# Expert mixing: second-layer bias split between GpSimd and VectorE, and the per-group interleaving of the expert phase

A Trainium2 kernel in raw Bass, reviewed for correctness before it was run.

## The reference

~~~python
import numpy as np
import jax
import jax.numpy as jnp
def _softmax(x, axis=-1):
    return jax.nn.softmax(x, axis=axis)
def _gelu(x):
    return jax.nn.gelu(x, approximate=True)
def _silu(x):
    return jax.nn.silu(x)
def _sigmoid(x):
    return jax.nn.sigmoid(x)
def _layernorm(x, axis=-1, eps=1e-05):
    m = jnp.mean(x, axis=axis, keepdims=True)
    v = jnp.var(x, axis=axis, keepdims=True)
    return (x - m) / jnp.sqrt(v + eps)
def _scatter_add(tgt, idx, src, axis=0):
    return tgt.at[idx].add(src)
def _segment_sum(src, seg, n):
    return jax.ops.segment_sum(src, seg, n)
kernel_name = 'mk_sandwich_d1_jaxref_r8_afd374'
def setup_inputs(seed: int=0):
    np.random.seed(seed)
    _w = jnp.asarray
    def _L0_attn_setup():
        import jax, jax.numpy as jnp
        import numpy as np
        D_MODEL = 128
        D_INNER = 256
        N_HEADS = 8
        HEAD_DIM = D_INNER // N_HEADS
        D_STATE = 64
        CHUNK = 64
        D_CONV = 4
        EPS = float(np.finfo(np.float32).eps)
        PROJ_OUT = 2 * D_INNER + 2 * N_HEADS * D_STATE + N_HEADS
        def rmsnorm(x, w):
            return x * jax.lax.rsqrt(jnp.mean(x * x, axis=-1, keepdims=True) + EPS) * w
        def ssd_scan(x, dt, B_in, C_in, A_log):
            Bz, S, H, P = x.shape
            N = B_in.shape[-1]
            nc = S // CHUNK
            A = -jnp.exp(A_log)
            resh = lambda t: jnp.moveaxis(t.reshape((Bz, nc, CHUNK) + t.shape[2:]), 1, 0)
            xs = (resh(x), resh(dt), resh(B_in), resh(C_in))
            mask = jnp.tril(jnp.ones((CHUNK, CHUNK), bool))
            h0 = jnp.zeros((Bz, H, P, N), jnp.float32)
            def step(h, inp):
                x_c, dt_c, B_c, C_c = inp
                lcs = jnp.cumsum(dt_c * A, axis=1)
                lcsT = jnp.transpose(lcs, (0, 2, 1))
                diff = lcsT[:, :, :, None] - lcsT[:, :, None, :]
                M = jnp.exp(jnp.where(mask, diff, -jnp.inf))
                G = jnp.einsum('blhn,bihn->bhli', C_c, B_c)
                intra = jnp.einsum('bhli,bihp->blhp', M * G, x_c)
                inter = jnp.einsum('blh,blhn,bhpn->blhp', jnp.exp(lcs), C_c, h)
                total_decay = jnp.exp(lcsT[:, :, -1])
                h_new = total_decay[:, :, None, None] * h + jnp.einsum('bhl,blhp,blhn->bhpn', M[:, :, -1, :], x_c, B_c)
                return (h_new, intra + inter)
            _, ys = jax.lax.scan(step, h0, xs)
            return jnp.moveaxis(ys, 0, 1).reshape(Bz, S, H, P)
        key = jax.random.key(seed)
        ks = jax.random.split(key, 8)
        hidden = jax.random.normal(ks[0], (2, 512, D_MODEL), jnp.float32)
        w_in_proj = 0.02 * jax.random.normal(ks[1], (D_MODEL, PROJ_OUT), jnp.float32)
        conv_w = 0.2 * jax.random.normal(ks[2], (D_INNER, 1, D_CONV), jnp.float32)
        conv_b = jnp.zeros((D_INNER,), jnp.float32)
        w_dt = 0.02 * jax.random.normal(ks[3], (N_HEADS, D_INNER), jnp.float32)
        b_dt = 0.02 * jax.random.normal(ks[4], (D_INNER,), jnp.float32)
        A_log = jax.random.uniform(ks[5], (N_HEADS,), jnp.float32, np.log(0.001), np.log(0.1))
        D = jnp.ones((N_HEADS,), jnp.float32)
        w_out_proj = 0.02 * jax.random.normal(ks[6], (D_INNER, D_MODEL), jnp.float32)
        return {'hidden': hidden, 'w_norm_in': jnp.ones((D_MODEL,), jnp.float32), 'w_in_proj': w_in_proj, 'conv_w': conv_w, 'conv_b': conv_b, 'w_dt': w_dt, 'b_dt': b_dt, 'A_log': A_log, 'D': D, 'w_norm_out': jnp.ones((D_INNER,), jnp.float32), 'w_out_proj': w_out_proj}
    _L0_attn_in = _L0_attn_setup()
    def _L0_ffn_setup():
        import jax, jax.numpy as jnp
        import numpy as np
        E = 8
        D = 128
        H = 256
        TOP_K = 2
        key = jax.random.key(seed)
        k_x, k_g, k_w1, k_w2 = jax.random.split(key, 4)
        B, S = (4, 256)
        inp = {'input': jax.random.normal(k_x, (B, S, D), dtype=jnp.float32), 'Wg': jax.random.normal(k_g, (D, E), dtype=jnp.float32) * 0.02, 'W1': jax.random.normal(k_w1, (E, D, H), dtype=jnp.float32) * 0.02, 'b1': jnp.zeros((E, H), dtype=jnp.float32), 'W2': jax.random.normal(k_w2, (E, H, D), dtype=jnp.float32) * 0.02, 'b2': jnp.zeros((E, D), dtype=jnp.float32)}
        return inp
    _L0_ffn_in = _L0_ffn_setup()
    _d = {'L0_attn_hidden': _L0_attn_in['hidden'], 'L0_attn_w_norm_in': _L0_attn_in['w_norm_in'], 'L0_attn_w_in_proj': _L0_attn_in['w_in_proj'], 'L0_attn_conv_w': _L0_attn_in['conv_w'], 'L0_attn_conv_b': _L0_attn_in['conv_b'], 'L0_attn_w_dt': _L0_attn_in['w_dt'], 'L0_attn_b_dt': _L0_attn_in['b_dt'], 'L0_attn_A_log': _L0_attn_in['A_log'], 'L0_attn_D': _L0_attn_in['D'], 'L0_attn_w_norm_out': _L0_attn_in['w_norm_out'], 'L0_attn_w_out_proj': _L0_attn_in['w_out_proj'], 'L0_ffn_Wg': _L0_ffn_in['Wg'], 'L0_ffn_W1': _L0_ffn_in['W1'], 'L0_ffn_b1': _L0_ffn_in['b1'], 'L0_ffn_W2': _L0_ffn_in['W2'], 'L0_ffn_b2': _L0_ffn_in['b2']}
    _x0 = _d['L0_attn_hidden']
    _d['L0_attn_hidden'] = jax.random.normal(jax.random.fold_in(jax.random.key(seed), 1), (8, 1024, 128), dtype=_x0.dtype)
    del _x0
    return _d
def reference(L0_attn_hidden, L0_attn_w_norm_in, L0_attn_w_in_proj, L0_attn_conv_w, L0_attn_conv_b, L0_attn_w_dt, L0_attn_b_dt, L0_attn_A_log, L0_attn_D, L0_attn_w_norm_out, L0_attn_w_out_proj, L0_ffn_Wg, L0_ffn_W1, L0_ffn_b1, L0_ffn_W2, L0_ffn_b2):
    def _L0_attn_ref(hidden, w_norm_in, w_in_proj, conv_w, conv_b, w_dt, b_dt, A_log, D, w_norm_out, w_out_proj):
        import jax, jax.numpy as jnp
        import numpy as np
        D_MODEL = 128
        D_INNER = 256
        N_HEADS = 8
        HEAD_DIM = D_INNER // N_HEADS
        D_STATE = 64
        CHUNK = 64
        D_CONV = 4
        EPS = float(np.finfo(np.float32).eps)
        PROJ_OUT = 2 * D_INNER + 2 * N_HEADS * D_STATE + N_HEADS
        def rmsnorm(x, w):
            return x * jax.lax.rsqrt(jnp.mean(x * x, axis=-1, keepdims=True) + EPS) * w
        def ssd_scan(x, dt, B_in, C_in, A_log):
            Bz, S, H, P = x.shape
            N = B_in.shape[-1]
            nc = S // CHUNK
            A = -jnp.exp(A_log)
            resh = lambda t: jnp.moveaxis(t.reshape((Bz, nc, CHUNK) + t.shape[2:]), 1, 0)
            xs = (resh(x), resh(dt), resh(B_in), resh(C_in))
            mask = jnp.tril(jnp.ones((CHUNK, CHUNK), bool))
            h0 = jnp.zeros((Bz, H, P, N), jnp.float32)
            def step(h, inp):
                x_c, dt_c, B_c, C_c = inp
                lcs = jnp.cumsum(dt_c * A, axis=1)
                lcsT = jnp.transpose(lcs, (0, 2, 1))
                diff = lcsT[:, :, :, None] - lcsT[:, :, None, :]
                M = jnp.exp(jnp.where(mask, diff, -jnp.inf))
                G = jnp.einsum('blhn,bihn->bhli', C_c, B_c)
                intra = jnp.einsum('bhli,bihp->blhp', M * G, x_c)
                inter = jnp.einsum('blh,blhn,bhpn->blhp', jnp.exp(lcs), C_c, h)
                total_decay = jnp.exp(lcsT[:, :, -1])
                h_new = total_decay[:, :, None, None] * h + jnp.einsum('bhl,blhp,blhn->bhpn', M[:, :, -1, :], x_c, B_c)
                return (h_new, intra + inter)
            _, ys = jax.lax.scan(step, h0, xs)
            return jnp.moveaxis(ys, 0, 1).reshape(Bz, S, H, P)
        Bz, S, _ = hidden.shape
        residual = hidden
        h = rmsnorm(hidden, w_norm_in)
        proj = h @ w_in_proj
        o1, o2 = (D_INNER, 2 * D_INNER)
        o3 = o2 + N_HEADS * D_STATE
        o4 = o3 + N_HEADS * D_STATE
        z = proj[..., :o1]
        x = proj[..., o1:o2]
        B_flat = proj[..., o2:o3]
        C_flat = proj[..., o3:o4]
        dt_raw = proj[..., o4:]
        xt = jnp.transpose(x, (0, 2, 1))
        xc = jax.lax.conv_general_dilated(xt, conv_w, (1,), [(D_CONV - 1, 0)], dimension_numbers=('NCH', 'OIH', 'NCH'), feature_group_count=D_INNER) + conv_b[None, :, None]
        x = jax.nn.silu(jnp.transpose(xc, (0, 2, 1)))
        dt = jax.nn.softplus(dt_raw @ w_dt + b_dt)
        dt_h = dt.reshape(Bz, S, N_HEADS, HEAD_DIM).mean(-1)
        B_ssm = B_flat.reshape(Bz, S, N_HEADS, D_STATE)
        C_ssm = C_flat.reshape(Bz, S, N_HEADS, D_STATE)
        x_h = x.reshape(Bz, S, N_HEADS, HEAD_DIM)
        y = ssd_scan(x_h, dt_h, B_ssm, C_ssm, A_log)
        y = y + x_h * D[None, None, :, None]
        y = y.reshape(Bz, S, D_INNER)
        y = y * jax.nn.silu(z)
        y = rmsnorm(y, w_norm_out)
        return residual + y @ w_out_proj
    def _L0_ffn_ref(input, Wg, W1, b1, W2, b2):
        import jax, jax.numpy as jnp
        import numpy as np
        E = 8
        D = 128
        H = 256
        TOP_K = 2
        logits = jnp.einsum('bsd,de->bse', input, Wg)
        probs = jax.nn.softmax(logits, axis=-1)
        top_vals, top_idx = jax.lax.top_k(probs, TOP_K)
        top_vals = top_vals / jnp.sum(top_vals, axis=-1, keepdims=True)
        onehot = jax.nn.one_hot(top_idx, E, dtype=input.dtype)
        mask = jnp.sum(onehot, axis=2)
        scores = jnp.sum(onehot * top_vals[..., None], axis=2)
        xm = input[None] * jnp.moveaxis(mask, -1, 0)[..., None]
        h = jnp.einsum('ebsd,edh->ebsh', xm, W1) + b1[:, None, None, :]
        h = jax.nn.relu(h)
        y = jnp.einsum('ebsh,ehd->ebsd', h, W2) + b2[:, None, None, :]
        out = jnp.sum(y * jnp.moveaxis(scores, -1, 0)[..., None], axis=0)
        return out
    x = L0_attn_hidden
    x = x + _layernorm(_L0_attn_ref(_layernorm(x, axis=-1), L0_attn_w_norm_in, L0_attn_w_in_proj, L0_attn_conv_w, L0_attn_conv_b, L0_attn_w_dt, L0_attn_b_dt, L0_attn_A_log, L0_attn_D, L0_attn_w_norm_out, L0_attn_w_out_proj), axis=-1)
    x = x + _layernorm(_L0_ffn_ref(_layernorm(x, axis=-1), L0_ffn_Wg, L0_ffn_W1, L0_ffn_b1, L0_ffn_W2, L0_ffn_b2), axis=-1)
    return x
_drawn_inputs = setup_inputs
def setup_inputs(seed=0):
    import zlib
    import numpy as np
    out = dict(_drawn_inputs(seed))
    spreads = {'L0_attn_w_norm_in': (1.0, 0.2),
     'L0_attn_conv_b': (0.0, 0.1),
     'L0_attn_D': (1.0, 0.2),
     'L0_attn_w_norm_out': (1.0, 0.2),
     'L0_ffn_b1': (0.0, 0.1),
     'L0_ffn_b2': (0.0, 0.1)}
    factors = {'L0_attn_w_dt': 64.0, 'L0_attn_b_dt': 41.261}
    for name, (base, spread) in spreads.items():
        noise = np.random.default_rng([zlib.crc32(name.encode()), seed]).standard_normal(out[name].shape)
        drawn = base * np.exp(spread * noise) if base else spread * noise
        out[name] = jnp.asarray(drawn.astype(out[name].dtype))
    for name, factor in factors.items():
        out[name] = (out[name] * factor).astype(out[name].dtype)
    return out
~~~

## The kernel before

This version passed the check below.

Parts that the change does not touch are left out, as marked.

~~~python
from contextlib import ExitStack
import numpy as np
import concourse.bass as bass
from concourse import mybir
ALU = mybir.AluOpType
ACT = mybir.ActivationFunctionType
F32 = mybir.dt.float32
F32R = mybir.dt.float32r
BF16 = mybir.dt.bfloat16
AX = mybir.AxisListType.X
P = 128
BATCH, SEQ, D = 8, 1024, 128
TOK = BATCH * SEQ
TILES = TOK // P
TG = 4
GT = TG * P
GROUPS = TOK // GT
GB = SEQ // GT
DI, NH, HD, NS, KC = 256, 8, 32, 64, 4
NP = NH // 2
HH = NH // 2
SLOTS = 4
NB = DI // P
O_X, O_B, O_C, O_DT = DI, 2 * DI, 2 * DI + NH * NS, 2 * DI + 2 * NH * NS
PROJ = O_DT + NH
WCOLS = O_DT + DI
LN_EPS = 1e-5
RMS_EPS = float(np.finfo(np.float32).eps)
NE, FH = 8, 256
FB = FH // P
PARTS = 3
class Signal:
    def __init__(self, nc, name, per):
        self.sem, self.per = nc.alloc_semaphore(name), per
    def of(self, idx, k=None):
        return idx * self.per + (self.per if k is None else k)
def due(idx):
    return not isinstance(idx, int) or idx >= 0
def apart(eng, idx):
    if not isinstance(idx, int):
# ... lines 41 to 43 left out
def build(nc, hidden, w_norm_in, w_in, conv_w, conv_b, w_dt, b_dt, a_log, d_skip, w_norm_out, w_out,
          wg, w1, b1, w2, b2, out):
    xall = nc.alloc_sbuf_tensor("xall", [P, TILES, D], F32)
    banks = [nc.alloc_psum_tensor(f"bank{i}", [P, 512], F32) for i in range(8)]
# ... lines 48 to 73 left out
def static(a, n):
    return slice(a, a + n)
def dynamic(a, n):
    return bass.ds(a, n)
def col(i, w=P):
    return slice(i * w, (i + 1) * w)
def attention(nc, buffers, xall, banks, hidden, w_norm_in, w_in, conv_w, conv_b, w_dt, b_dt, a_log,
              d_skip, w_norm_out, w_out):
    def keep(name, shape, dt=F32):
        return nc.alloc_sbuf_tensor(name, shape, dt)
    def sb(name, shape, dt=F32):
        return buffers.enter_context(nc.sbuf_tensor(name, shape, dt))
    def sig(name, per=1):
        return Signal(nc, name, per)
    PE, DVE, SE, PL = nc.tensor, nc.vector, nc.scalar, nc.gpsimd
    ident = keep("ident", [P, P])
# ... lines 90 to 159 left out
    loaded0 = nc.alloc_semaphore("x_first_group_loaded")
    loaded_second = nc.alloc_semaphore("x_second_group_loaded")
    loaded1 = nc.alloc_semaphore("x_other_groups_loaded")
    w_loaded = nc.alloc_semaphore("projection_loaded")
    v_loaded = nc.alloc_semaphore("other_weights_loaded")
# ... lines 165 to 218 left out
    def fr_uses(f, g):
# ... lines 220 to 224 left out
        for n, (key, s, k) in enumerate(products):
            if g is not None and n % SLOTS == SLOTS // 2:
                seq.append((("xtr", n // SLOTS), xtok_ready, g * TG + n // SLOTS, 1))
            seq.append(((key,), s, f, k) if f is not None else None)
        return seq
    FRONT = [["h", "dt0", "dt1", "x0"], ["x1", "b0", "b1", "b2"], ["b3", "c0", "c1", "a"], ["c2", "c3", "z0", "z1"]]
    BLOCK = {"dt0": O_DT, "dt1": O_DT + P, "x0": O_X, "x1": O_X + P, "z0": 0, "z1": P}
    BLOCK.update({f"b{j}": O_B + j * P for j in range(NP)})
    BLOCK.update({f"c{j}": O_C + j * P for j in range(NP)})
    FR_INDEX = {k: n for n, k in enumerate(sum(FRONT, []))}
    class Front:
# ... lines 236 to 238 left out
        def bank(self, *key):
            return banks[self.at[key] % 2]
        def free(self, eng, *key):
            both = self.before + self.seq
# ... lines 243 to 248 left out
    def load_all(sp):
        small = dict(allow_slow_non_contiguous=True)
        v = hidden.rearrange("b (n p) d -> p (b n) d", p=P)
        first = 2 * TG
        cvec = lambda a: a.rearrange("(n p) -> p n", p=P)
        sp.dma_start(xall[:, 0:TG, :], v[:, 0:TG, :]).then_inc(loaded0, 16)
        sp.dma_start(wraw, w_in).then_inc(w_loaded, 16)
        sp.dma_start(wn_in[:], cvec(w_norm_in), **small).then_inc(w_loaded, 16)
        sp.dma_start(wdt_rows[:], w_dt).then_inc(w_loaded, 16)
        sp.dma_start(xall[:, TG:first, :], v[:, TG:first, :]).then_inc(loaded_second, 16)
        sp.dma_start(bdt[:], cvec(b_dt), **small).then_inc(v_loaded, 16)
        sp.dma_start(cw[:], conv_w.rearrange("(n p) o k -> p n (o k)", p=P)).then_inc(v_loaded, 16)
# ... lines 261 to 264 left out
        for n in range(NB):
            for q in range(P // HD):
                hh = n * (P // HD) + q
                sp.dma_start(dcol[q * HD:(q + 1) * HD, n:n + 1],
                             d_skip[hh:hh + 1].rearrange("(h o) -> h o", o=1).to_broadcast([HD, 1]), **small
                             ).then_inc(v_loaded, 16)
        sp.dma_start(xall[:, first:TILES, :], v[:, first:TILES, :]).then_inc(loaded1, 16)
    W_LOADS = 3 * 16
    V_LOADS = (6 + NH) * 16
    CONST_IDENT = 3
# ... lines 275 to 281 left out
    def pool_selectors(pl):
        done = CONST_IDENT
        for buf in (hsum, sel_a, negsel, sel_e):
            PL.memset(buf[:], 0.0).then_inc(const_step.sem, 1)
            done += 1
        pl.wait_ge(const_step.sem, done)
        for n in range(NB):
            for q in range(P // HD):
                PL.memset(hsum[q * HD:(q + 1) * HD, n, n * 4 + q:n * 4 + q + 1], 1.0).then_inc(const_step.sem, 1)
                done += 1
        for k in range(PARTS):
            pl.wait_ge(const_step.sem, done)
            PL.affine_select(out=sel_a[:], in_=sel_a[:], compare_op=ALU.not_equal, fill=1.0, base=-32 * k,
                             pattern=[[-1, NH], [0, P]], channel_multiplier=1).then_inc(const_step.sem, 1)
            PL.affine_select(out=negsel[:], in_=negsel[:], compare_op=ALU.not_equal, fill=-1.0, base=-32 * k,
                             pattern=[[-1, NH], [0, P]], channel_multiplier=1).then_inc(const_step.sem, 1)
            for n in range(NB):
                v = sel_e[:, n, :].rearrange("p (q d) -> p q d", d=HD)
                PL.affine_select(out=v, in_=v, compare_op=ALU.not_equal, fill=1.0, base=-32 * k - 4 * n,
                                 pattern=[[-1, P // HD], [0, HD]], channel_multiplier=1).then_inc(const_step.sem, 1)
            done += 2 + NB
        assert done == CONSTS
    CONSTS = CONST_IDENT + 4 + NB * 4 + PARTS * (2 + NB)
    CLEARED = 6
# ... lines 306 to 312 left out
    PREP_PROJ = 6
    PREP = PREP_PROJ + 2 + NB + 1
# ... lines 315 to 345 left out
    def act_prepare(act):
# ... lines 347 to 351 left out
        SE.activation(alog[:], alog[:], ACT.Exp).then_inc(prep_act.sem, 1)
    def dve_stats(dve, f, dyn):
        xg = lambda i: xall[:, dyn(f * TG + i, 1), :].rearrange("p o d -> p (o d)")
        if due(f - 1):
            dve.wait_ge(coef_step.sem, coef_step.of(f - 1))
# ... lines 357 to 405 left out
    def pe_front(pe, f, par, fr, i, slot):
# ... lines 407 to 409 left out
        if key == "h":
            pe.wait_ge(h_ready.sem, h_ready.of(f))
            for i in range(TG):
                mm = PE.transpose(bank[:, col(i)], h[:, par, i, :], ident[:])
        elif key == "a":
            if isinstance(f, int) and f == 0:
                pe.wait_ge(const_step.sem, CONSTS)
            pe.wait_ge(dtr_ready.sem, dtr_ready.of(f))
            for n in range(NB):
                mm = PE.matmul(bank[0:NH, :], hsum[:, n, :], dtv[:, n, :], start=n == 0, stop=n == NB - 1)
        else:
            if key == "dt0":
                pe.wait_ge(thi_ready.sem, thi_ready.of(f))
# ... lines 423 to 430 left out
    def fdone(f, key):
        return fr_done.of(f, FR_INDEX[key] + 1)
    def act_front(act, f, par, fr, i, slot):
        key = FRONT[i][slot]
# ... lines 435 to 445 left out
        if key in ("x0", "x1"):
# ... lines 447 to 455 left out
            if n == 0:
                SE.activation(dta[:], dta[:], ACT.Exp, scale=-1.0).then_inc(dta_ready.sem, 1)
            else:
                SE.activation(dta[:], dta[:], ACT.Ln, bias=1.0).then_inc(dta_ready.sem, 1)
        if key == "b3":
# ... lines 461 to 478 left out
        if key in ("z0", "z1"):
            n = int(key[1])
            act.wait_ge(fr_done.sem, fdone(f, key))
            if n:
                act.wait_ge(zt_ready.sem, zt_ready.of(f, n))
            elif due(f - 1):
                act.wait_ge(zt_ready.sem, zt_ready.of(f - 1))
            SE.activation(zth[:], fr.bank(key)[:], ACT.Tanh).then_inc(zth_ready.sem, 1)
# ... lines 487 to 491 left out
    def dve_conv(dve, f, par, taps):
        for k in taps:
            for n in range(NB):
                dve.wait_ge(xraw_ready.sem, xraw_ready.of(f, n + 1))
                src = xraw[:, par, n, k:k + GT]
                if k == 0:
                    DVE.tensor_scalar(xt[par][:, n, :], src, cw[:, n, 0:1], cb[:, n:n + 1], ALU.mult, ALU.add
                                      ).then_inc(conv_step.sem, 1)
                else:
                    dve.wait_ge(conv_step.sem, conv_step.of(f, (k - 1) * NB + n + 1))
                    DVE.scalar_tensor_tensor(out=xt[par][:, n, :], in0=src, scalar=cw[:, n, k:k + 1],
                                             in1=xt[par][:, n, :], op0=ALU.mult, op1=ALU.add
                                             ).then_inc(conv_step.sem, 1)
    def dve_front(dve, f, par, fr, i, slot):
# ... lines 506 to 539 left out
        if key == "c2":
            dve.wait_ge(scan_ready.sem, scan_ready.of(f))
            if due(f - 2):
                dve.wait_ge(ee_done.sem, ee_done.of((f - 2) * TG + TG - 1))
            pr = lambda k: parts[32 * k:32 * k + NH, par, :]
            DVE.tensor_scalar(pr(0), cs[:], ascale[:, 0:1], None, ALU.mult).then_inc(part_ready.sem, 1)
            dve.wait_ge(part_ready.sem, part_ready.of(f, 1))
# ... lines 547 to 563 left out
    def pool_history(pl, f, par, first_of_batch):
        if due(f - 2):
            pl.wait_ge(conv_step.sem, conv_step.of(f - 2))
        if first_of_batch:
            apart(pl, f)
            PL.memset(xraw[:, par, :, 0:KC - 1], 0.0).then_inc(hist_ready.sem, 1)
        else:
            if due(f - 1):
                pl.wait_ge(xraw_ready.sem, xraw_ready.of(f - 1))
# ... lines 573 to 607 left out
    def pe_turns(pe, t, i, g, par, fr):
# ... lines 609 to 622 left out
        for n in range(NB):
            PE.matmul(banks[6][:, col(n)], sel_e[:, n, :], parts[:, par, c], start=True, stop=True,
                      skip_group_check=True)
        last = parts[:, par, i * P + P - 1:i * P + P]
        PE.matmul(banks[6][:, DI:DI + NH], last.to_broadcast([P, P]), sel_a[:, :, 0], start=True, stop=True,
                  skip_group_check=True).then_inc(ee_done.sem, 1)
    def pe_out_tile(pe, t, tp, last=False):
        pe.wait_ge(y4_ready.sem, y4_ready.of(t))
        pe.wait_ge(ysum_ready.sem, ysum_ready.of(t))
        if last:
            pe.wait_ge(state_ready.sem, state_ready.of(t))
        else:
            pe.wait_ge(btok_ready.sem, btok_ready.of(t + 1))
        bank = banks[7]
# ... lines 637 to 814 left out
    def dve_post2(dve, g, dyn):
# ... lines 816 to 819 left out
        for i in range(TG):
            dve.wait_ge(xb_ready.sem, xb_ready.of(g, i + 1))
            DVE.scalar_tensor_tensor(out=xall[:, dyn(g * TG + i, 1), :].rearrange("p o d -> p (o d)"),
                                     in0=ob[:, i, :], scalar=pt[:, 3, i:i + 1],
                                     in1=xb[:, i, :], op0=ALU.mult, op1=ALU.add).then_inc(x2_ready.sem, 1)
    def run(eng, what, b, u, last, moe=None):
        g = b * GB + u
        dyn = static if isinstance(b, int) else dynamic
        par = u
        ahead = not (last and u == GB - 1)
        f = g + 1 if ahead else None
        prior = fr_uses(g, g - 1 if not (isinstance(g, int) and g == 0) else None)
        if isinstance(g, int) and g == 0:
            prior = [x for x in prior if x]
        fr = Front(g, f, prior)
        norm = not (last)
        for i in range(TG):
            t, tp = g * TG + i, i % 2
            what(eng, t=t, i=i, g=g, f=f, par=par, tp=tp, fr=fr, dyn=dyn, norm=norm, moe=None if ahead else moe,
                 end_of_batch=u == GB - 1 and i == TG - 1, begin=isinstance(t, int) and t == 0, fu=(u + 1) % GB)
    def pe_body(pe, t, i, g, f, par, tp, fr, dyn, norm, moe, end_of_batch, begin, fu):
# ... lines 841 to 856 left out
    def act_body(act, t, i, g, f, par, tp, fr, dyn, norm, moe, end_of_batch, begin, fu):
# ... lines 858 to 870 left out
        if not begin:
            act_out(act, t - 1, (i - 1) % TG, par if i else 1 - par, g)
        if f is not None:
            act_front(act, f, fu, fr, i, 3)
        if i == 3 and norm:
            act_h(act, g + 2, par, dyn)
    def dve_body(dve, t, i, g, f, par, tp, fr, dyn, norm, moe, end_of_batch, begin, fu):
# ... lines 878 to 883 left out
        if moe and i == 2:
            moe.dve_stats(dve, 0, static)
        if moe and i == 3:
            moe.dve_h(dve, 0, static)
# ... lines 888 to 895 left out
        if i == 0 and norm:
            dve_stats(dve, g + 2, dyn)
        if i == 0 and has_post and not (isinstance(g, int) and g == 1):
            dve_post2(dve, g - 2, dyn)
# ... lines 900 to 930 left out
    G_LAST, T_LAST = GROUPS - 1, TILES - 1
    def tensor_program(pe, moe):
# ... lines 933 to 939 left out
        over_sequences(pe, pe_body, moe)
        pe_out_tile(pe, T_LAST, T_LAST % 2, last=True)
    def scalar_program(act, moe):
        act.wait_ge(loaded0, 16)
# ... lines 944 to 950 left out
            if i == 0:
                act.wait_ge(loaded_second, 16)
                act_h(act, 1, 1, static)
        act.wait_ge(loaded1, 16)
        over_sequences(act, act_body, moe)
        act_square(act, T_LAST, T_LAST % 2)
        act_out(act, T_LAST, TG - 1, 1, G_LAST)
    def vector_program(dve, moe):
        dve.wait_ge(loaded0, 16)
        dve_stats(dve, 0, static)
        dve_clear(dve)
        dve_prepare(dve)
        dve.wait_ge(loaded_second, 16)
        dve_stats(dve, 1, static)
        dve_prepare_small(dve)
        dve.wait_ge(cleared.sem, CLEARED)
        fr = Front(None, 0, [])
        for i in range(TG):
            for slot in range(SLOTS):
                dve_front(dve, 0, 0, fr, i, slot)
        dve.wait_ge(loaded1, 16)
        over_sequences(dve, dve_body, moe)
        moe.dve_route_a(dve, 0)
        dve_post2(dve, G_LAST - 1, static)
        dve_xn(dve, G_LAST, static)
        moe.dve_route_b(dve, 0, 0)
        dve_post1(dve, G_LAST, 1)
        dve_post2(dve, G_LAST, static)
    def gpsimd_program(pl, moe):
        pool_identity(pl)
        pool_norm(pl, 0, static)
        moe.pool_constants(pl)
        pool_norm(pl, 1, static)
        pool_history(pl, 0, 0, True)
        pool_selectors(pl)
        pool_softplus(pl, 0)
        pl.wait_ge(cleared.sem, CLEARED)
        over_sequences(pl, pool_body, moe)
        pool_squares(pl, T_LAST, T_LAST % 2)
        pool_post1(pl, G_LAST, 1)
        pool_post2(pl, G_LAST)
    def sync_program(sp):
        load_all(sp)
        sp.wait_ge(fr_done.sem, fr_done.of(G_LAST))
        sp.wait_ge(zt_ready.sem, zt_ready.of(G_LAST))
        sp.wait_ge(part_ready.sem, part_ready.of(G_LAST))
        sp.wait_ge(ctd_ready.sem, ctd_ready.of(G_LAST))
        sp.wait_ge(xt_ready.sem, xt_ready.of(G_LAST))
        sp.wait_ge(y4_ready.sem, y4_ready.of(G_LAST * TG - 1))
    this = Part()
    this.ident = ident
# ... lines 1002 to 1013 left out
    this.gpsimd = gpsimd_program
    return this
def experts(nc, buffers, xall, banks, att, wg_d, w1_d, b1_d, w2_d, b2_d, out):
    def sb(name, shape, dt=F32):
        return buffers.enter_context(nc.sbuf_tensor("moe_" + name, shape, dt))
    def sig(name, per=1):
        return Signal(nc, "moe_" + name, per)
    PE, DVE, SE, PL = nc.tensor, nc.vector, nc.scalar, nc.gpsimd
    ident, neghalf = att.ident, att.neghalf
    up_banks, down_banks, turn_bank, logit_bank = banks[2:6], banks[6:8], banks[0], banks[1]
    rank = att.rank
    b2 = sb("b2", [P, NE, D])
    b2mix = sb("b2_mix", [P, 2, TG, D])
    w1f = sb("w1", [P, NE, FH])
    w1hi = sb("w1_hi", [P, NE, FH], F32R)
    w1lo = sb("w1_lo", [P, NE, FH], F32R)
    w2 = sb("w2", [P, NE, FB, D])
    wg = sb("wg", [P, NE])
    b1row = sb("b1_rows", [NE * FB, P])
    b1 = sb("b1", [P, NE * FB])
    st6 = sb("st6", [P, TG, 6])
    mv = sb("mv", [P, TG, 2])
    lnt = sb("lnt", [P, 4, TG])
    h = sb("h", [P, TG, D])
    thi = sb("t_hi", [P, 2, GT], F32R)
    tlo = sb("t_lo", [P, 2, GT], F32R)
    tf = sb("t", [P, GT])
    route = sb("route", [P, 10, TG, NE])
    rmax = sb("rmax", [P, 6, TG])
    scores = sb("scores", [P, 2, TG, NE])
    hid = sb("hid", [P, 2, FB, GT])
    acc = sb("acc", [P, 2, TG, D])
    post = sb("post", [P, 4, TG])
    pst6 = sb("pst6", [P, TG, 6])
    pmv = sb("pmv", [P, TG, 2])
    xb = sb("xb", [P, TG, D])
    outb = sb("outb", [P, 2, TG, D])
    loaded = nc.alloc_semaphore("moe_weights_loaded")
    LOADS = 5 * 16
    const_step = sig("ranks_made", 1)
    prep_act = sig("w1_hi_made", 1)
    mix_step = sig("b2_mix_steps", NE - 1)
    b2_step = sig("b2_steps", NE // 2 * TG + 1)
    prep = sig("weights_prepared", 1)
    prep_pe = sig("b1_turned", 1)
    ln_stats = sig("ln_stats_ready", 2 * TG)
    coef_step = sig("ln_coefficient_steps", 4)
    h_ready = sig("h_ready", TG)
    turned = sig("h_turned")
    thi_ready = sig("t_hi_ready")
    tf_ready = sig("t_ready")
    tlo_ready = sig("t_lo_ready")
    logits = sig("logits_done")
    route_a = sig("route_before_exp", 2)
    exp_ready = sig("exp_ready")
    ROUTE = 13
    route_b = sig("route_steps", ROUTE)
    up_done = sig("up_done", NE * FB)
    hid_ready = sig("hidden_ready", NE * FB)
    down_done = sig("down_done", NE)
    acc_step = sig("mix_steps", NE * TG)
    stats2 = sig("post_stats", 2 * TG)
    post_pool = sig("post_ln", 4)
    xb_ready = sig("xb_ready", TG)
    out_ready = sig("out_ready", TG)
    stored = [nc.alloc_semaphore(f"moe_stored{u}") for u in range(2)]
    def tile(g, i, dyn):
        return xall[:, dyn(g * TG + i, 1), :].rearrange("p o d -> p (o d)")
    def pool_constants(pl):
        for e in range(NE):
# ... lines 1084 to 1093 left out
    PREP = 2
    def pe_first(pe):
# ... lines 1096 to 1100 left out
        pe_logits(pe, 0)
    def dve_stats(dve, f, dyn):
        if isinstance(f, int) and f == 0:
            dve.wait_ge(loaded, LOADS)
# ... lines 1105 to 1158 left out
    def pe_logits(pe, f):
        pe.wait_ge(tf_ready.sem, tf_ready.of(f))
        if due(f - 1):
            pe.wait_ge(route_a.sem, route_a.of(f - 1))
        for i in range(TG):
            mm = PE.matmul(logit_bank[:, i * NE:(i + 1) * NE], tf[:, col(i)], wg[:], start=True, stop=True,
                           skip_group_check=True)
        mm.then_inc(logits.sem, 1)
    def wide(v):
        return v.rearrange("p (t o) -> p t o", o=1).to_broadcast([P, TG, NE])
    def dve_route_a(dve, f):
        lg = logit_bank[:, 0:TG * NE].rearrange("p (t e) -> p t e", e=NE)
        dve.wait_ge(logits.sem, logits.of(f))
        if due(f - 1):
            dve.wait_ge(route_b.sem, route_b.of(f - 1))
        DVE.tensor_reduce(rmax[:, 0, :], lg, AX, ALU.max).then_inc(route_a.sem, 1)
        dve.wait_ge(route_a.sem, route_a.of(f, 1))
        if due(f - 1):
            dve.wait_ge(exp_ready.sem, exp_ready.of(f - 1))
        DVE.tensor_tensor(route[:, 0], lg, wide(rmax[:, 0, :]), ALU.subtract).then_inc(route_a.sem, 1)
    def act_exp(act, f):
        act.wait_ge(route_a.sem, route_a.of(f))
        if due(f - 1):
            act.wait_ge(route_b.sem, route_b.of(f - 1))
        SE.activation(route[:, 1], route[:, 0], ACT.Exp).then_inc(exp_ready.sem, 1)
    def dve_route_b(dve, f, par):
        d, e, r = route[:, 0], route[:, 1], lambda k: route[:, 2 + k]
        dve.wait_ge(route_a.sem, route_a.of(f))
        if isinstance(f, int) and f == 0:
            dve.wait_ge(const_step.sem, const_step.of(0, NE))
        DVE.scalar_tensor_tensor(out=r(0), in0=d, scalar=0.0, in1=rank[:], op0=ALU.is_equal,
                                 op1=ALU.mult).then_inc(route_b.sem, 1)
        dve.wait_ge(route_b.sem, route_b.of(f, 1))
        DVE.tensor_reduce(rmax[:, 1, :], r(0), AX, ALU.max).then_inc(route_b.sem, 1)
        dve.wait_ge(route_b.sem, route_b.of(f, 2))
        DVE.tensor_tensor(r(1), rank[:], wide(rmax[:, 1, :]), ALU.is_equal).then_inc(route_b.sem, 1)
        dve.wait_ge(route_b.sem, route_b.of(f, 3))
        DVE.scalar_tensor_tensor(out=r(2), in0=r(1), scalar=-1e30, in1=d, op0=ALU.mult,
                                 op1=ALU.add).then_inc(route_b.sem, 1)
        dve.wait_ge(route_b.sem, route_b.of(f, 4))
        DVE.tensor_reduce(rmax[:, 2, :], r(2), AX, ALU.max).then_inc(route_b.sem, 1)
        dve.wait_ge(route_b.sem, route_b.of(f, 5))
        DVE.tensor_tensor(r(3), r(2), wide(rmax[:, 2, :]), ALU.is_equal).then_inc(route_b.sem, 1)
        dve.wait_ge(route_b.sem, route_b.of(f, 6))
        DVE.tensor_tensor(r(4), r(3), rank[:], ALU.mult).then_inc(route_b.sem, 1)
        dve.wait_ge(route_b.sem, route_b.of(f, 7))
        DVE.tensor_reduce(rmax[:, 3, :], r(4), AX, ALU.max).then_inc(route_b.sem, 1)
        dve.wait_ge(route_b.sem, route_b.of(f, 8))
        DVE.tensor_tensor(r(5), rank[:], wide(rmax[:, 3, :]), ALU.is_equal).then_inc(route_b.sem, 1)
        dve.wait_ge(route_b.sem, route_b.of(f, 9))
        DVE.tensor_tensor(r(6), r(1), r(5), ALU.add).then_inc(route_b.sem, 1)
        dve.wait_ge(route_b.sem, route_b.of(f, 10))
        dve.wait_ge(exp_ready.sem, exp_ready.of(f))
        DVE.tensor_tensor(r(7), r(6), e, ALU.mult).then_inc(route_b.sem, 1)
        dve.wait_ge(route_b.sem, route_b.of(f, 11))
        DVE.tensor_reduce(rmax[:, 4, :], r(7), AX, ALU.add).then_inc(route_b.sem, 1)
        dve.wait_ge(route_b.sem, route_b.of(f, 12))
        DVE.reciprocal(rmax[:, 5, :], rmax[:, 4, :]).then_inc(route_b.sem, 1)
        dve.wait_ge(route_b.sem, route_b.of(f))
        if due(f - 2):
            dve.wait_ge(acc_step.sem, acc_step.of(f - 2))
            dve.wait_ge(mix_step.sem, mix_step.of(f - 2))
        DVE.tensor_tensor(scores[:, par], r(7), wide(rmax[:, 5, :]), ALU.mult).then_inc(score_ready.sem, 1)
    score_ready = sig("scores_ready")
    def pe_up(pe, g, par, e):
        if e == 0:
            pe.wait_ge(thi_ready.sem, thi_ready.of(g))
            pe.wait_ge(tlo_ready.sem, tlo_ready.of(g))
        for n in range(FB):
            k = e * FB + n
            bank = up_banks[k % 4]
            if k >= 4:
                pe.wait_ge(hid_ready.sem, hid_ready.of(g, k - 3))
            else:
                if due(g - 1):
                    pe.wait_ge(hid_ready.sem, hid_ready.of(g - 1, NE * FB + k - 3))
            w = slice(n * P, (n + 1) * P)
            PE.matmul(bank[:], w1hi[:, e, w], thi[:, par, :], start=True, stop=False)
            PE.matmul(bank[:], w1hi[:, e, w], tlo[:, par, :], start=False, stop=False)
            PE.matmul(bank[:], w1lo[:, e, w], thi[:, par, :], start=False, stop=True).then_inc(up_done.sem, 1)
    def act_hidden(act, g, e):
        for n in range(FB):
            k = e * FB + n
            act.wait_ge(up_done.sem, up_done.of(g, k + 1))
            if e > 1 or due(g - 1):
                act.wait_ge(down_done.sem, down_done.of(g, e - 1))
            SE.activation(hid[:, e % 2, n, :], up_banks[k % 4][:], ACT.Relu, bias=b1[:, k:k + 1]
                          ).then_inc(hid_ready.sem, 1)
    def pe_down(pe, g, e):
        bank = down_banks[e % 2]
        if e > 1 or due(g - 1):
            pe.wait_ge(acc_step.sem, acc_step.of(g, (e - 1) * TG))
        elif e == 0:
            pe.wait_ge(att.y_step.sem, att.y_step.of(att.t_last))
        else:
            pe.wait_ge(att.og_ready.sem, att.og_ready.of(att.t_last))
        pe.wait_ge(hid_ready.sem, hid_ready.of(g, (e + 1) * FB))
        for i in range(TG):
            for n in range(FB):
                mm = PE.matmul(bank[:, col(i)], hid[:, e % 2, n, col(i)], w2[:, e, n, :], start=n == 0,
                               stop=n == FB - 1, skip_group_check=True)
        mm.then_inc(down_done.sem, 1)
    POOL_B2 = NE // 2
    BIAS_AT = POOL_B2 + 1
    def pool_bias(pl, g, par):
        pl.wait_ge(score_ready.sem, score_ready.of(g))
        if due(g - 1):
            pl.wait_ge(b2_step.sem, b2_step.of(g - 1, b2_count(BIAS_AT, 0) - 1))
        for e in range(POOL_B2):
            b = b2[:, e, :].rearrange("p (o d) -> p o d", o=1).to_broadcast([P, TG, D])
            s = scores[:, par, :, e:e + 1].to_broadcast([P, TG, D])
            if e == 0:
                apart(pl, g)
                PL.tensor_tensor(b2mix[:, 0], b, s, ALU.mult).then_inc(mix_step.sem, 1)
            else:
                if e > 1:
                    pl.wait_ge(mix_step.sem, mix_step.of(g, 2 * e - 1))
                apart(pl, g)
                PL.tensor_tensor(b2mix[:, 1], b, s, ALU.mult).then_inc(mix_step.sem, 1)
                pl.wait_ge(mix_step.sem, mix_step.of(g, 2 * e))
                apart(pl, g)
                PL.tensor_tensor(b2mix[:, 0], b2mix[:, 0], b2mix[:, 1], ALU.add).then_inc(mix_step.sem, 1)
    def b2_count(e, i):
        return (e - POOL_B2) * TG + i + 1 + (1 if e >= BIAS_AT else 0)
    def dve_mix(dve, g, par, e):
        dve.wait_ge(down_done.sem, down_done.of(g, e + 1))
        if e == 0:
            dve.wait_ge(score_ready.sem, score_ready.of(g))
            if due(g - 2):
                dve.wait_ge(stats2.sem, stats2.of(g - 2))
                dve.wait_ge(out_ready.sem, out_ready.of(g - 2))
        if e == BIAS_AT:
            dve.wait_ge(mix_step.sem, mix_step.of(g))
            dve.wait_ge(b2_step.sem, b2_step.of(g, b2_count(e - 1, TG - 1)))
            DVE.tensor_tensor(acc[:, par, :, :], acc[:, par, :, :], b2mix[:, 0], ALU.add).then_inc(b2_step.sem, 1)
        for i in range(TG):
            y, s = down_banks[e % 2][:, col(i)], scores[:, par, i, e:e + 1]
            if e > POOL_B2:
                dve.wait_ge(b2_step.sem, b2_step.of(g, b2_count(e, 0) - 1 if e == BIAS_AT else b2_count(e - 1, i)))
            elif e:
                dve.wait_ge(acc_step.sem, acc_step.of(g, (e - 1) * TG + i + 1))
            if e == 0:
                DVE.tensor_scalar(acc[:, par, i, :], y, s, None, ALU.mult).then_inc(acc_step.sem, 1)
            else:
                DVE.scalar_tensor_tensor(out=acc[:, par, i, :], in0=y, scalar=s, in1=acc[:, par, i, :],
                                         op0=ALU.mult, op1=ALU.add).then_inc(acc_step.sem, 1)
        if e >= POOL_B2:
            for i in range(TG):
                dve.wait_ge(acc_step.sem, acc_step.of(g, e * TG + i + 1))
                DVE.scalar_tensor_tensor(out=acc[:, par, i, :], in0=b2[:, e, :], scalar=scores[:, par, i, e:e + 1],
                                         in1=acc[:, par, i, :], op0=ALU.mult, op1=ALU.add).then_inc(b2_step.sem, 1)
    def dve_post1(dve, g, par):
        if due(g - 1):
            dve.wait_ge(post_pool.sem, post_pool.of(g - 1))
        for i in range(TG):
            dve.wait_ge(b2_step.sem, b2_step.of(g, b2_count(NE - 1, i)))
            DVE.bn_stats(pst6[:, i, :], acc[:, par, i, :]).then_inc(stats2.sem, 1)
        for i in range(TG):
            dve.wait_ge(stats2.sem, stats2.of(g, i + 1))
            apart(dve, g)
            DVE.bn_aggr(pmv[:, i, :], pst6[:, i, :]).then_inc(stats2.sem, 1)
    def pool_post(pl, g):
        pl.wait_ge(stats2.sem, stats2.of(g))
        if due(g - 1):
            pl.wait_ge(out_ready.sem, out_ready.of(g - 1))
        apart(pl, g)
        PL.tensor_scalar(post[:, 0, :], pmv[:, :, 1], LN_EPS, None, ALU.add).then_inc(post_pool.sem, 1)
        pl.wait_ge(post_pool.sem, post_pool.of(g, 1))
        apart(pl, g)
        PL.tensor_tensor(post[:, 1, :], post[:, 0, :], neghalf[:], ALU.pow).then_inc(post_pool.sem, 1)
        pl.wait_ge(post_pool.sem, post_pool.of(g, 2))
        apart(pl, g)
        PL.tensor_scalar(post[:, 2, :], pmv[:, :, 0], -1.0, None, ALU.mult).then_inc(post_pool.sem, 1)
        pl.wait_ge(post_pool.sem, post_pool.of(g, 3))
        apart(pl, g)
        PL.tensor_tensor(post[:, 3, :], post[:, 2, :], post[:, 1, :], ALU.mult).then_inc(post_pool.sem, 1)
    def dve_post2(dve, g, par, b, dyn):
        dve.wait_ge(post_pool.sem, post_pool.of(g))
        for i in range(TG):
            DVE.tensor_scalar(xb[:, i, :], tile(g, i, dyn), post[:, 3, i:i + 1], None,
                              ALU.add).then_inc(xb_ready.sem, 1)
        if not (isinstance(b, int) and b == 0):
            dve.wait_ge(stored[par], 1 + b * 16)
        for i in range(TG):
            dve.wait_ge(xb_ready.sem, xb_ready.of(g, i + 1))
            DVE.scalar_tensor_tensor(out=outb[:, par, i, :], in0=acc[:, par, i, :], scalar=post[:, 1, i:i + 1],
                                     in1=xb[:, i, :], op0=ALU.mult, op1=ALU.add).then_inc(out_ready.sem, 1)
    ov = out.rearrange("b (n p) d -> p (b n) d", p=P)
    def pe_body(pe, b, u, dyn, first, last):
        g, par = 2 * b + u, u
        for e in range(NE):
            pe_up(pe, g, par, e)
            if e:
                pe_down(pe, g, e - 1)
            elif not first:
                pe_down(pe, g - 1, NE - 1)
            if e == 2 and not last:
                pe_turn(pe, g + 1)
            if e == 4 and not last:
                pe_logits(pe, g + 1)
    def act_body(act, b, u, dyn, first, last):
        g, par = 2 * b + u, u
        for e in range(NE):
            act_hidden(act, g, e)
            if e == 2 and not last:
                act_turned(act, g + 1, 1 - par)
            if e == 5 and not last:
                act_exp(act, g + 1)
    def dve_body(dve, b, u, dyn, first, last):
        g, par = 2 * b + u, u
        if not last:
            dve_stats(dve, g + 1, dyn)
        for e in range(NE):
            if e:
                dve_mix(dve, g, par, e - 1)
            elif not first:
                dve_mix(dve, g - 1, 1 - par, NE - 1)
                dve_post1(dve, g - 1, 1 - par)
            if e == 1 and not last:
                dve_h(dve, g + 1, dyn)
            if e == 2 and not first:
                dve_post2(dve, g - 1, 1 - par, b if u else b - 1, dyn)
            if e == 3 and not last:
                dve_turned(dve, g + 1, 1 - par)
            if e == 5 and not last:
                dve_route_a(dve, g + 1)
            if e == 6 and not last:
                dve_route_b(dve, g + 1, 1 - par)
    def pool_body(pl, b, u, dyn, first, last):
        g = 2 * b + u
        if not last:
            pool_norm(pl, g + 1)
        if not first:
            pool_post(pl, g - 1)
        pool_bias(pl, g, u)
    def over_groups(eng, body):
        for u in range(2):
            body(eng, 0, u, static, u == 0, False)
        with eng.Fori(1, GROUPS // 2 - 1) as b:
            for u in range(2):
                body(eng, b, u, dynamic, False, False)
        for u in range(2):
            body(eng, GROUPS // 2 - 1, u, static, False, u == 1)
    LAST = GROUPS - 1
    def sync_program(sp):
        sp.dma_start(w1f[:], w1_d.rearrange("e d h -> d e h")).then_inc(loaded, 16)
        sp.dma_start(b1row[:], b1_d.rearrange("e (n p) -> (e n) p", p=P)).then_inc(loaded, 16)
        sp.dma_start(wg[:], wg_d).then_inc(loaded, 16)
        sp.dma_start(w2[:], w2_d.rearrange("e (n p) d -> p e n d", p=P)).then_inc(loaded, 16)
        sp.dma_start(b2[:], b2_d.rearrange("(o e) d -> o e d", o=1).to_broadcast([P, NE, D])).then_inc(loaded, 16)
        for u in range(2):
            sp.nop(nofuse=True).then_inc(stored[u], 1)
        with sp.Fori(0, GROUPS // 2) as b:
# ... lines 1412 to 1418 left out
        over_groups(pe, pe_body)
        pe_down(pe, LAST, NE - 1)
    def scalar_program(act):
        act_exp(act, 0)
        over_groups(act, act_body)
    def vector_program(dve):
        over_groups(dve, dve_body)
        dve_mix(dve, LAST, 1, NE - 1)
        dve_post1(dve, LAST, 1)
        dve_post2(dve, LAST, 1, GROUPS // 2 - 1, static)
    def gpsimd_program(pl):
        over_groups(pl, pool_body)
        pool_post(pl, LAST)
    this = Part()
    this.pool_constants = pool_constants
    this.act_prepare = act_prepare
    this.dve_prepare = dve_prepare
    this.dve_prepare_b1 = dve_prepare_b1
    this.pe_first = pe_first
    this.act_turned = act_turned
    this.dve_stats = dve_stats
    this.dve_h = dve_h
    this.dve_turned = dve_turned
    this.dve_route_a = dve_route_a
    this.dve_route_b = dve_route_b
    this.pool_norm = pool_norm
    this.sync = sync_program
    this.tensor = tensor_program
    this.scalar = scalar_program
    this.vector = vector_program
    this.gpsimd = gpsimd_program
    return this
_INS = ["L0_attn_hidden", "L0_attn_w_norm_in", "L0_attn_w_in_proj", "L0_attn_conv_w", "L0_attn_conv_b",
        "L0_attn_w_dt", "L0_attn_b_dt", "L0_attn_A_log", "L0_attn_D", "L0_attn_w_norm_out", "L0_attn_w_out_proj",
        "L0_ffn_Wg", "L0_ffn_W1", "L0_ffn_b1", "L0_ffn_W2", "L0_ffn_b2"]
_OUTS = [((BATCH, SEQ, D), "float32")]
def kernel(**inputs):
    import numpy as _np
    import concourse.bacc as _bacc
    from concourse import mybir as _mybir
    from concourse.bass_utils import run_bass_kernel_spmd as _run
    nc = _bacc.Bacc("TRN2", target_bir_lowering=False, num_devices=1)
    arrays, args = {}, []
    for name in _INS:
        a = _np.ascontiguousarray(inputs[name])
        arrays[f"in_{name}_dram"] = a
        args.append(nc.dram_tensor(f"in_{name}_dram", a.shape, _mybir.dt.from_np(a.dtype), kind="ExternalInput").ap())
    for i, (shape, dtype) in enumerate(_OUTS):
        dt = _mybir.dt.from_np(_np.dtype(dtype))
        args.append(nc.dram_tensor(f"out_{i}_dram", shape, dt, kind="ExternalOutput").ap())
    build(nc, *args)
    r = _run(nc, [arrays], core_ids=[0])
    return r.results[0]["out_0_dram"]
~~~

## The change

The change takes work off VectorE in the expert phase. GpSimd now builds the score-weighted `b2` sum for six experts, and VectorE adds only experts 3 and 4 itself. The GpSimd sum joins the accumulator once, after the last expert. The next group's LayerNorm, transpose and logit steps move about one expert later, and routing is split so that the part needing the exponentials (`dve_route_c`) runs after the part that does not.

~~~diff
--- before.py
+++ after.py
@@ -972,9 +972,10 @@
         over_sequences(dve, dve_body, moe)
         moe.dve_route_a(dve, 0)
         dve_post2(dve, G_LAST - 1, static)
         dve_xn(dve, G_LAST, static)
-        moe.dve_route_b(dve, 0, 0)
+        moe.dve_route_b(dve, 0)
+        moe.dve_route_c(dve, 0, 0)
         dve_post1(dve, G_LAST, 1)
         dve_post2(dve, G_LAST, static)
     def gpsimd_program(pl, moe):
         pool_identity(pl)
@@ -1051,10 +1052,10 @@
     loaded = nc.alloc_semaphore("moe_weights_loaded")
     LOADS = 5 * 16
     const_step = sig("ranks_made", 1)
     prep_act = sig("w1_hi_made", 1)
-    mix_step = sig("b2_mix_steps", NE - 1)
-    b2_step = sig("b2_steps", NE // 2 * TG + 1)
+    mix_step = sig("b2_mix_steps", 2 * (NE - 2) - 1)
+    b2_step = sig("b2_steps", 2 * TG + 1)
     prep = sig("weights_prepared", 1)
     prep_pe = sig("b1_turned", 1)
     ln_stats = sig("ln_stats_ready", 2 * TG)
     coef_step = sig("ln_coefficient_steps", 4)
@@ -1180,9 +1181,9 @@
         act.wait_ge(route_a.sem, route_a.of(f))
         if due(f - 1):
             act.wait_ge(route_b.sem, route_b.of(f - 1))
         SE.activation(route[:, 1], route[:, 0], ACT.Exp).then_inc(exp_ready.sem, 1)
-    def dve_route_b(dve, f, par):
+    def dve_route_b(dve, f):
         d, e, r = route[:, 0], route[:, 1], lambda k: route[:, 2 + k]
         dve.wait_ge(route_a.sem, route_a.of(f))
         if isinstance(f, int) and f == 0:
             dve.wait_ge(const_step.sem, const_step.of(0, NE))
@@ -1206,8 +1207,10 @@
         dve.wait_ge(route_b.sem, route_b.of(f, 8))
         DVE.tensor_tensor(r(5), rank[:], wide(rmax[:, 3, :]), ALU.is_equal).then_inc(route_b.sem, 1)
         dve.wait_ge(route_b.sem, route_b.of(f, 9))
         DVE.tensor_tensor(r(6), r(1), r(5), ALU.add).then_inc(route_b.sem, 1)
+    def dve_route_c(dve, f, par):
+        e, r = route[:, 1], lambda k: route[:, 2 + k]
         dve.wait_ge(route_b.sem, route_b.of(f, 10))
         dve.wait_ge(exp_ready.sem, exp_ready.of(f))
         DVE.tensor_tensor(r(7), r(6), e, ALU.mult).then_inc(route_b.sem, 1)
         dve.wait_ge(route_b.sem, route_b.of(f, 11))
@@ -1257,62 +1260,61 @@
             for n in range(FB):
                 mm = PE.matmul(bank[:, col(i)], hid[:, e % 2, n, col(i)], w2[:, e, n, :], start=n == 0,
                                stop=n == FB - 1, skip_group_check=True)
         mm.then_inc(down_done.sem, 1)
-    POOL_B2 = NE // 2
-    BIAS_AT = POOL_B2 + 1
+    DVE_B2 = (3, 4)
     def pool_bias(pl, g, par):
         pl.wait_ge(score_ready.sem, score_ready.of(g))
         if due(g - 1):
-            pl.wait_ge(b2_step.sem, b2_step.of(g - 1, b2_count(BIAS_AT, 0) - 1))
-        for e in range(POOL_B2):
+            pl.wait_ge(b2_step.sem, b2_step.of(g - 1))
+        done = 0
+        for e in [e for e in range(NE) if e not in DVE_B2]:
             b = b2[:, e, :].rearrange("p (o d) -> p o d", o=1).to_broadcast([P, TG, D])
             s = scores[:, par, :, e:e + 1].to_broadcast([P, TG, D])
-            if e == 0:
+            if done == 0:
                 apart(pl, g)
                 PL.tensor_tensor(b2mix[:, 0], b, s, ALU.mult).then_inc(mix_step.sem, 1)
-            else:
-                if e > 1:
-                    pl.wait_ge(mix_step.sem, mix_step.of(g, 2 * e - 1))
-                apart(pl, g)
-                PL.tensor_tensor(b2mix[:, 1], b, s, ALU.mult).then_inc(mix_step.sem, 1)
-                pl.wait_ge(mix_step.sem, mix_step.of(g, 2 * e))
-                apart(pl, g)
-                PL.tensor_tensor(b2mix[:, 0], b2mix[:, 0], b2mix[:, 1], ALU.add).then_inc(mix_step.sem, 1)
-    def b2_count(e, i):
-        return (e - POOL_B2) * TG + i + 1 + (1 if e >= BIAS_AT else 0)
+                done = 1
+                continue
+            pl.wait_ge(mix_step.sem, mix_step.of(g, done))
+            apart(pl, g)
+            PL.tensor_tensor(b2mix[:, 1], b, s, ALU.mult).then_inc(mix_step.sem, 1)
+            pl.wait_ge(mix_step.sem, mix_step.of(g, done + 1))
+            apart(pl, g)
+            PL.tensor_tensor(b2mix[:, 0], b2mix[:, 0], b2mix[:, 1], ALU.add).then_inc(mix_step.sem, 1)
+            done += 2
     def dve_mix(dve, g, par, e):
         dve.wait_ge(down_done.sem, down_done.of(g, e + 1))
         if e == 0:
             dve.wait_ge(score_ready.sem, score_ready.of(g))
             if due(g - 2):
                 dve.wait_ge(stats2.sem, stats2.of(g - 2))
                 dve.wait_ge(out_ready.sem, out_ready.of(g - 2))
-        if e == BIAS_AT:
-            dve.wait_ge(mix_step.sem, mix_step.of(g))
-            dve.wait_ge(b2_step.sem, b2_step.of(g, b2_count(e - 1, TG - 1)))
-            DVE.tensor_tensor(acc[:, par, :, :], acc[:, par, :, :], b2mix[:, 0], ALU.add).then_inc(b2_step.sem, 1)
         for i in range(TG):
             y, s = down_banks[e % 2][:, col(i)], scores[:, par, i, e:e + 1]
-            if e > POOL_B2:
-                dve.wait_ge(b2_step.sem, b2_step.of(g, b2_count(e, 0) - 1 if e == BIAS_AT else b2_count(e - 1, i)))
-            elif e:
-                dve.wait_ge(acc_step.sem, acc_step.of(g, (e - 1) * TG + i + 1))
             if e == 0:
                 DVE.tensor_scalar(acc[:, par, i, :], y, s, None, ALU.mult).then_inc(acc_step.sem, 1)
+                continue
+            if e - 1 in DVE_B2:
+                dve.wait_ge(b2_step.sem, b2_step.of(g, DVE_B2.index(e - 1) * TG + i + 1))
             else:
-                DVE.scalar_tensor_tensor(out=acc[:, par, i, :], in0=y, scalar=s, in1=acc[:, par, i, :],
-                                         op0=ALU.mult, op1=ALU.add).then_inc(acc_step.sem, 1)
-        if e >= POOL_B2:
+                dve.wait_ge(acc_step.sem, acc_step.of(g, (e - 1) * TG + i + 1))
+            DVE.scalar_tensor_tensor(out=acc[:, par, i, :], in0=y, scalar=s, in1=acc[:, par, i, :],
+                                     op0=ALU.mult, op1=ALU.add).then_inc(acc_step.sem, 1)
+        if e in DVE_B2:
             for i in range(TG):
                 dve.wait_ge(acc_step.sem, acc_step.of(g, e * TG + i + 1))
                 DVE.scalar_tensor_tensor(out=acc[:, par, i, :], in0=b2[:, e, :], scalar=scores[:, par, i, e:e + 1],
                                          in1=acc[:, par, i, :], op0=ALU.mult, op1=ALU.add).then_inc(b2_step.sem, 1)
+        if e == NE - 1:
+            dve.wait_ge(mix_step.sem, mix_step.of(g))
+            dve.wait_ge(acc_step.sem, acc_step.of(g))
+            DVE.tensor_tensor(acc[:, par, :, :], acc[:, par, :, :], b2mix[:, 0], ALU.add).then_inc(b2_step.sem, 1)
     def dve_post1(dve, g, par):
         if due(g - 1):
             dve.wait_ge(post_pool.sem, post_pool.of(g - 1))
         for i in range(TG):
-            dve.wait_ge(b2_step.sem, b2_step.of(g, b2_count(NE - 1, i)))
+            dve.wait_ge(b2_step.sem, b2_step.of(g))
             DVE.bn_stats(pst6[:, i, :], acc[:, par, i, :]).then_inc(stats2.sem, 1)
         for i in range(TG):
             dve.wait_ge(stats2.sem, stats2.of(g, i + 1))
             apart(dve, g)
@@ -1351,40 +1353,43 @@
             if e:
                 pe_down(pe, g, e - 1)
             elif not first:
                 pe_down(pe, g - 1, NE - 1)
-            if e == 2 and not last:
+            if e == 3 and not last:
                 pe_turn(pe, g + 1)
-            if e == 4 and not last:
+            if e == 5 and not last:
                 pe_logits(pe, g + 1)
     def act_body(act, b, u, dyn, first, last):
         g, par = 2 * b + u, u
         for e in range(NE):
             act_hidden(act, g, e)
-            if e == 2 and not last:
+            if e == 3 and not last:
                 act_turned(act, g + 1, 1 - par)
-            if e == 5 and not last:
+            if e == 6 and not last:
                 act_exp(act, g + 1)
     def dve_body(dve, b, u, dyn, first, last):
         g, par = 2 * b + u, u
-        if not last:
-            dve_stats(dve, g + 1, dyn)
         for e in range(NE):
             if e:
                 dve_mix(dve, g, par, e - 1)
             elif not first:
                 dve_mix(dve, g - 1, 1 - par, NE - 1)
+            if e == 0 and not last:
+                dve_stats(dve, g + 1, dyn)
+            if e == 1 and not first:
                 dve_post1(dve, g - 1, 1 - par)
-            if e == 1 and not last:
+            if e == 2 and not last:
                 dve_h(dve, g + 1, dyn)
-            if e == 2 and not first:
+            if e == 3 and not first:
                 dve_post2(dve, g - 1, 1 - par, b if u else b - 1, dyn)
-            if e == 3 and not last:
+            if e == 4 and not last:
                 dve_turned(dve, g + 1, 1 - par)
             if e == 5 and not last:
                 dve_route_a(dve, g + 1)
             if e == 6 and not last:
-                dve_route_b(dve, g + 1, 1 - par)
+                dve_route_b(dve, g + 1)
+            if e == 7 and not last:
+                dve_route_c(dve, g + 1, 1 - par)
     def pool_body(pl, b, u, dyn, first, last):
         g = 2 * b + u
         if not last:
             pool_norm(pl, g + 1)
@@ -1440,8 +1445,9 @@
     this.dve_h = dve_h
     this.dve_turned = dve_turned
     this.dve_route_a = dve_route_a
     this.dve_route_b = dve_route_b
+    this.dve_route_c = dve_route_c
     this.pool_norm = pool_norm
     this.sync = sync_program
     this.tensor = tensor_program
     this.scalar = scalar_program
~~~

## The check

The check is the build for the chip, then a run in the instruction-level simulator with its race detector on. The run must end, and the outputs must be finite and agree with the reference within bounds. The ways it can end:

A. it passes
B. a data race: two accesses to the same memory (SBUF, PSUM or DRAM) that nothing orders, a PSUM bank conflict among them
C. a semaphore race: a wait that different increments can meet, or an increment or clear that is not ordered with a wait and can change what the wait sees
D. deadlock or hang: instructions wait on each other for ever, whether the build finds the cycle, the simulator stops, or the run times out
E. NaN or inf turns up in an output or on the way
F. wrong values: finite, but they differ from the reference by more than the check allows
G. a read of memory that was never written or still holds another tile's data, or an access out of bounds
H. the build refuses the kernel: no space, an operand or instruction that the hardware rules do not allow, or a check of the builder such as low-precision accumulation
I. the chip stops the program with an error

## The review, before the run

**Semaphore counts.**
- `mix_step` is declared with `2 * (NE - 2) - 1` = 11. `pool_bias` visits experts 0, 1, 2, 5, 6, 7: one multiply, then five multiply-and-add pairs, which is 1 + 10 = 11. `done` runs 1, 3, 5, 7, 9, 11, and each wait equals the increments already issued.
- `b2_step` is declared with `2 * TG + 1` = 9. VectorE gives 4 at e=3, 4 at e=4 and 1 at e=7.
- `route_b` stays at 13: ten steps in `dve_route_b` (the `r(6)` add is the tenth), then `r(7)`, `rmax[:, 4]` and `rmax[:, 5]` in `dve_route_c`. The first wait there, `route_b.of(f, 10)`, matches.
- `acc_step` stays at 32.

**`acc` chain.** The Trainium skill's VectorE page says program order alone does not make a same-engine read-after-write safe, so each link needs a wait.
- e=4 waits for `b2_step` i+1, and e=5 waits for 4+i+1.
- e=1–3, 6 and 7 wait for the previous expert's `acc_step`.
- The bias adds wait for `acc_step.of(g, e * TG + i + 1)`.
- The final add waits for `acc_step.of(g)`, which includes the earlier bias adds through e=5.
- `dve_post1` waits for the whole of `b2_step.of(g)`.
- Reuse two groups later is held by `stats2.of(g - 2)` and `out_ready.of(g - 2)`. Moving `dve_post1(g-1)` behind `dve_mix(g, 0)` is safe because the two use opposite halves of `acc`.

**`b2mix`.** It has one copy.
- GpSimd's first write waits for `b2_step.of(g - 1)`, whose ninth increment is the VectorE read.
- That read waited for `mix_step.of(g - 1)`.
- Inside `pool_bias`, `mix_step` waits separate every multiply and add. This covers the cross-core GpSimd hazard and the reuse of `b2mix[:, 1]`.

**`scores` and `route`.**
- `dve_route_c(f)` waits for `acc_step.of(f - 2)` and `mix_step.of(f - 2)`. The first implies the bias adds of e=3 and e=4, because e=5 waited for them.
- `r(7)` and `rmax[:, 5]` were last read by the scores multiply of f-1. `dve_mix(f-1, 0)` already waited for its `score_ready`.
- `act_exp` and `dve_route_a` keep their waits on the full `route_b.of(f - 1)`.

**Deadlock, engine by engine.** This is the place that deserves the least trust.
- VectorE's `dve_h(g+1)` at e=2 follows mix 1, which needs `pe_down(1)` at PE e=2. `pe_turn` at PE e=3 comes after that.
- `act_turned` at ACT e=3 precedes `dve_turned` at e=4. `pe_logits` follows at PE e=5, after `pe_down(4)`.
- `dve_route_a` stays at e=5 after mix 4. Besides its waits on group g's `route_b` and `exp_ready`, it needs only those logits, whose input `tf` was finished at ACT e=3.
- `act_exp` at ACT e=6 needs `route_a` from VectorE e=5. PE can reach `pe_up(7)` with `act_hidden(5)` alone, so ACT does not stall it in a cycle.
- `dve_route_c` at e=7 follows mix 6, which already needed `act_hidden(6)`; `act_exp` is the next ACT work.
- GpSimd body g is norm(g+1), post(g-1), bias(g). The norm needs `dve_stats(g+1)` at VectorE e=0, behind `dve_mix(g-1, 7)`. That needs bias(g-1), which GpSimd ran in its previous body.
- `pool_post(g-1)` needs `dve_post1` at e=1, and bias(g) is needed only in VectorE's next body. No cycle.

**Ends of the loop.** For g=0, `dve_stats(1)` still runs at e=0 without a mix before it. For the last group, the trailing `dve_mix(dve, LAST, 1, NE - 1)` performs the final add. Both callers of the split routing functions are updated, and `this.dve_route_c` is exported.

**PSUM.** `pe_down` still waits for `acc_step` two experts back. The final add reads SBUF only. The logit bank is still guarded by `route_a.of(f - 1)`.

**Numerics and shapes.** Only the order of fp32 bias additions changes. `acc[:, par, :, :]` and `b2mix[:, 0]` are both `[P, TG, D]`. The eight experts are covered once: 3 and 4 on VectorE, the other six on GpSimd.

The residual doubt is an omitted line that relied on the old placement of the transpose steps. The relative order of those steps per engine is unchanged.

A 88%, B 4%, C 1%, D 4%, E 0.5%, F 1%, G 0.5%, H 1%, I 0%.

Forecast: A

## The result

The version passed the check.

## Why

The run passed with the race detector on, so every access it saw was ordered and no engine stalled for good. No earlier failing try is shown. The reasons below come from the code, and the broken variants named are not run.

**The counts.** `pool_bias` visits experts 0, 1, 2, 5, 6 and 7. One multiply and five multiply-and-add pairs give 11 increments, which is `2 * (NE - 2) - 1`. VectorE gives `b2_step` four increments at e=3, four at e=4 and one for the final add. That is 9, or `2 * TG + 1`.
- With `mix_step` left at the old 7, VectorE's wait in group 0 would pass after seven of eleven steps. Nothing would then order its read of `b2mix[:, 0]` after GpSimd's last adds into it.
- With `b2_step` left at the old 17, `dve_post1` of group 0 would ask for 17 when 9 had been issued. VectorE alone issues them, so it would wait for ever.

**The chain on `acc`.** All links run on VectorE, and the Trainium skill's VectorE page says that program order does not make a same-engine read-after-write safe.
- The multiply-adds of e=4 and e=5 wait through `DVE_B2.index(e - 1) * TG + i + 1`, that is for 1–4 and 5–8. The other multiply-adds wait for `acc_step.of(g, (e - 1) * TG + i + 1)`.
- The final add waits for `acc_step.of(g)`. It needs no wait on the bias adds, because e=4 and e=5 waited for them before raising `acc_step`.
- Had e=5 used the plain `acc_step` wait, the e=4 bias add and the e=5 multiply-add would have met on one tile with no wait between them in the last group, where no `dve_route_a` runs between the two.

**The single `b2mix`.** From group 1 on, GpSimd starts the bias sum of group g only after `pl.wait_ge(b2_step.sem, b2_step.of(g - 1))`. The ninth increment of that group is the very add that reads `b2mix[:, 0]`. A wait for eight would not cover that read by itself. In this code `pool_post(g - 1)`, which GpSimd runs just before, orders it as well: it waits for `stats2.of(g - 1)`, and `dve_post1` raises that only after waiting for `b2_step.of(g - 1)`. Within a group, `mix_step.of(g, done)` keeps `b2mix[:, 1]` from being rewritten before its add has finished.

**`scores` and `route`.** `dve_route_c(f)` still waits for `acc_step.of(f - 2)` and `mix_step.of(f - 2)` before it rewrites a half of `scores`. The split falls between steps 10 and 11 of `route_b`, and `dve_route_c` opens with `route_b.of(f, 10)`. The total stays 13, so the users of `route_b.of(f - 1)` needed no edit.

**The new cross-engine order.** In body g, VectorE first runs `dve_mix(g - 1, ...)` for the last expert, then `dve_stats(g + 1)`. GpSimd runs `pool_bias(g - 1)` in body g-1, then `pool_norm(g + 1)` first in body g. VectorE's final add waits for `pool_bias(g - 1)`, which is already behind GpSimd, and `pool_norm(g + 1)`, whose body is left out, is taken to wait for the stats that follow. If so, and if the bias of g-1 had been placed after that norm, each engine would have waited for the other.

The transpose steps move by one expert on PE, ACT and VectorE together. `dve_h` at e=2 follows mix 1, which needs nothing from PE later than the `pe_down` that PE issues just before reaching e=3.

**Numerics.** Each expert's bias is added exactly once, and only the fp32 order changes.

**Not settled.** The bodies of `dve_h`, `pe_turn`, `act_turned`, `dve_turned` and `pool_norm`, and most of `dve_stats`, are left out, so their waits are known only through the pass. The error margin and any gain in time are not shown.

## On a chip

The pass shows ordering and values in the simulator; no run on a chip is shown, and neither is the speed the change aims at. The Trainium skill's GPSIMD page puts a two-input elementwise operation at about twice VectorE's time, and its SBUF page says that a VectorE instruction with two SBUF inputs contends with a GpSimd instruction that reads SBUF. Whether six experts on GpSimd pay off beside `dve_mix` is therefore open.

## The review in hindsight

The forecast was right. The deciding step was to recount both redeclared semaphores from the loops: "one multiply, then five multiply-and-add pairs, which is 1 + 10 = 11", and 4 + 4 + 1 = 9 for `b2_step`. It then matched the ninth increment to the read of `b2mix`, which is the direct guard on its reuse. The walk through body g-1 and body g covered the cross-engine wait that moved to the end of the group, VectorE's final add on GpSimd's sum.

One small gap: the deadlock part does not list the waits of `pool_bias(g)` itself, on `score_ready.of(g)` and `b2_step.of(g - 1)`. Both are met earlier. For g of 1 or more, the scores of g come from VectorE's e=7 in body g-1, and `pool_post(g - 1)`, which GpSimd runs first, waits for `stats2.of(g - 1)`, which `dve_post1` raises only after waiting for `b2_step.of(g - 1)`. The remaining doubt was put on the left-out transpose lines, which was fair.

## What to carry to other kernels

When work moves from one engine to another, recount every semaphore whose per-trip total changes. Compare it with the declared figure and with each wait for a whole group. For a buffer with one copy, check that the writer's waits, directly or through another engine's waits, cover the increment of its last reader, not merely most of the group. Where links of a same-engine chain raise different semaphores, check that a wait, direct or through another engine's waits, or an explicit drain covers each link's predecessor and not only an older link, since the Trainium skill says that program order alone does not protect a VectorE read-after-write.
